# A change to a kernel

A Trainium2 kernel in raw Bass. Each change is traced through the code before it is run; then its result is given, and at the end why.

## The inputs

The reference program's inputs, by name, type and shape:

~~~text
L0_attn_x: float32 [1, 1024, 256]
L0_attn_wq: float32 [256, 256]
L0_attn_wk: float32 [256, 256]
L0_attn_wv: float32 [256, 256]
L0_attn_wo: float32 [256, 256]
L0_ffn_gate_weight: float32 [64, 256]
L0_ffn_w_gate: float32 [64, 256, 96]
L0_ffn_w_up: float32 [64, 256, 96]
L0_ffn_w_down: float32 [64, 96, 256]
~~~

## The kernel

This version passes the check below. Parts that the changes do not touch are left out, as marked.

~~~python
from contextlib import ExitStack
import concourse.bass as bass
from concourse import mybir
F32 = mybir.dt.float32
F32R = mybir.dt.float32r
BF16 = mybir.dt.bfloat16
I32 = mybir.dt.int32
U32 = mybir.dt.uint32
ALU = mybir.AluOpType
ACT = mybir.ActivationFunctionType
AX = mybir.AxisListType
P = 128
N = 1024
D = 256
NT = N // P
DC = D // P
H = 16
DK = D // H
HG = 4
G = H // HG
VW = 32
VC = 20
E = 64
K = 8
I = 96
W_ROW = DC * 2 * I
# ... lines 27 to 29 left out
EG = 4
NG = E // EG
XR = 272
ID, SLOT_AT = D, D + K
XROWS = N * K + 2 * P
SPILL_UNITS = 2 * P
# ... lines 36 to 39 left out
GBUFS = 4
# ... lines 41 to 44 left out
BOUNDED = "the table is made of experts clamped to E - 1"
B_BANKS, PV_BANK, A_BANKS = (0, 1, 2), 3, (5, 6, 7)
RING, GU_BANKS, EXTRA_BANK = (0, 1, 2), (5, 3), 7
# ... lines 48 to 56 stand in the diff
def a_units(i):
    if i < CT:
        low, width = [], (i + 1) * P
    else:
# ... lines 61 to 106 stand in the diff
                    here += units
    return at
def ring_order():
# ... lines 110 to 115 left out
def build(nc, x, cos, sin, w_in, w_out, w_gu, w_down, out):
    ctx = ExitStack()
    with ctx:
        def sb(name, shape, dt=F32):
            return ctx.enter_context(nc.sbuf_tensor(name, shape, dt))
        def sem(name):
            return ctx.enter_context(nc.semaphore(name))
# ... lines 123 to 129 left out
        x_sb = sb("x_sb", [P, NT, D])
        rows_sb = sb("rows", [P, 2 * (EG + 1) * XR + EG * D])
        rows = rows_sb[:, 0:NT * XR].rearrange("p (t d) -> p t d", d=XR)
        w_out_sb = sb("w_out_sb", [P, DC, D])
        ident = sb("ident", [P, P])
        ones = sb("ones", [P, P])
        ident_b = sb("ident_b", [P, P], BF16)
        ones_b = sb("ones_b", [P, P], BF16)
        zero_b = sb("zero_b", [P, P], BF16)
        before_b = sb("before_b", [P, P], BF16)
        base_b = sb("base_b", [P, P], BF16)
        mask_kq = sb("mask_kq", [P, P], BF16)
        fill_b = sb("fill_b", [P, 512], BF16)
# ... lines 143 to 149 left out
        v_aug = sb("v_aug", [P, NT, H, VC])
# ... lines 151 to 154 left out
        att_raw = sb("att_raw", [P, N])
        rec = sb("rec", [P, 4, HG])
        att = sb("att", [P, NT, D])
# ... lines 158 to 166 left out
        w_rank = sb("w_rank", [P, NT, K])
# ... lines 168 to 180 left out
        dst = sb("dst", [P, 4, EG + 1], I32)
        n_i = sb("n_i", [P, 2, E], I32)
        n_e = sb("n_e", [P, E])
        vectors = sb("vectors", [P, 4, E])
        columns = sb("columns", [P, 4])
        unit_at = sb("unit_at", [P, SPILL_UNITS])
# ... lines 187 to 197 stand in the diff
        attT = rows_sb[:, N:2 * N]
        front = ExitStack()
        def front_sb(name, shape, dt=F32):
            return front.enter_context(nc.sbuf_tensor(name, shape, dt))
        cos_sb = front_sb("cos_sb", [P, NT, DK])
        sin_sb = front_sb("sin_sb", [P, NT, DK])
        w_in_sb = front_sb("w_in_sb", [P, DC, WIN])
        xnT = front_sb("xnT", [P, DC, N])
        rope_c = front_sb("rope_c", [P, 2, 2 * D])
# ... lines 207 to 218 stand in the diff
        slot1 = [second.enter_context(nc.sbuf_tensor(name, [P, 2, HG, HALF], F32R)) for name in ("qz1", "kz1")]
        second.close()
        work = sb("work", [P, 2 * 2 * HG * HALF])
# ... lines 222 to 234 left out
        gathered = [work[:, b * K * D:(b + 1) * K * D].rearrange("p (k d) -> p k d", d=D) for b in range(GBUFS)]
# ... lines 236 to 240 left out
        qz = [slot0[0], slot1[0], slot2[0]]
        kz = [slot0[1], slot1[1], slot2[1]]
        ps = ctx.enter_context(nc.psum_tensor("ps", [P, 8, 512], F32))
# ... lines 244 to 252 left out
        s_clear = [sem(f"spare_rows_set{b}") for b in range(SLOTS)]
# ... lines 254 to 269 left out
        s_staged = [[sem(f"heads_staged{b}{c}") for c in range(2)] for b in range(SLOTS)]
        s_ap = sem("a_unit_made")
        s_ad = sem("a_unit_used")
        s_mx = sem("maxima_ready")
        s_neg = sem("negmax_ready")
        s_negd = [[sem(f"negmax_placed{b}{c}") for c in range(2)] for b in range(SLOTS)]
        s_bp = sem("scores_made")
        s_be = sem("probs_ready")
        s_pv = sem("pv_done")
        s_acc = sem("att_out")
        s_att = sem("att_normalised")
        s_aT = sem("att_transposed")
        s_aTe = sem("attT_ready")
        s_op = sem("out_projected")
        s_res = sem("residual_ready")
# ... lines 285 to 302 left out
        s_table = sem("spill_table")
# ... lines 304 to 329 left out
        s_ssc = sem("spill_results_scattered")
        s_sbeg = sem("spill_scatter_begun")
        s_srank = sem("spill_ranks")
# ... lines 333 to 338 stand in the diff
        SPILL_LOADS = 16 * 3 * EG
        CLEARS = (4, 4, 2)
        a_at = attention_order()
        a_order = [unit for units in a_at.values() for unit in units]
        a_no = {unit: n for n, unit in enumerate(a_order)}
        a_before = sum(len(units) for (g, _, _), units in a_at.items() if g < BEFORE_EXPERTS)
        neg_order = [unit[1:] for unit in a_order if unit[0] == "neg"]
        negs_before = sum(unit[0] == "neg" for unit in a_order[:a_before])
        assert len(neg_order) <= negs_before + 2
        ring = ring_order()
# ... lines 349 to 359 stand in the diff
        def ring_bank(kind, n, p):
            return ps[:, RING[ring_no[(kind, n, p)] % len(RING)], :]
        def wait_ring(eng, kind, n, p):
            turn = ring_no[(kind, n, p)] - len(RING)
            if turn >= 0:
                was, m, q = ring[turn]
# ... lines 366 to 379 left out
        def _(sp):
            xv = x.rearrange("(t p) d -> t p d", p=P)
            w_in_rows = w_in.rearrange("(c p) n -> p c n", p=P)
            for t in range(NT):
                sp.dma_start(x_sb[:, t, :], xv[t]).then_inc(s_x[t], 16)
# ... lines 385 to 387 left out
            sp.dma_start(w_out_sb[:, :, :], w_out.rearrange("(c p) n -> p c n", p=P)).then_inc(s_wload, 16)
# ... lines 389 to 393 left out
            def stage(g, c):
                n = slice(c * HALF, (c + 1) * HALF)
                f = D + g * HG * DK
                sp.wait_ge(s_clear[g % SLOTS], CLEARS[g % SLOTS])
                parts = qk_parts[f:f + HG * DK, :, n]
                for r, step, src in ((0, 1, parts), (32, 2, parts[:, 1:2]), (33, 2, parts[:, 0:1])):
                    sp.dma_start(kz[g % SLOTS][r:r // 32 * 32 + 32:step, c, :, :].bitcast(F32),
                                 src.rearrange("(j f) w n -> (f w) j n", j=HG)).then_inc(s_staged[g % SLOTS][c], 16)
                f = g * HG * DK
                for r in (0, 32):
                    sp.dma_start(qz[g % SLOTS][r:r + 2 * DK, c, :, :].bitcast(F32),
                                 qk_parts[f:f + HG * DK, :, n].rearrange("(j f) w n -> (f w) j n", j=HG),
                                 ).then_inc(s_staged[g % SLOTS][c], 16)
            def place_negmax(g, c):
                sp.wait_ge(s_neg, neg_order.index((g, c)) + 1)
                for r, src in ((96, neg_hi), (97, neg_lo)):
                    sp.dma_start(qz[g % SLOTS][r:r + 1, c, :, :].bitcast(F32).rearrange("o h (i q) -> o (h i) q", q=P),
                                 src[:, g % 2, c, :].bitcast(F32)).then_inc(s_negd[g % SLOTS][c], 16)
            for m in range(NT // 2):
                store_parts(m)
                if m == 1:
                    for b in range(2):
                        sp.wait_ge(s_parts[b], 32)
                    stage(0, 0)
# ... lines 418 to 425 stand in the diff
                sp.dma_start(wdn[n % 2][0:I, :], w_down[n].rearrange("i e d -> i (e d)")).then_inc(s_wd[n % 2], 16)
            def registers(table, top):
                _, v = nc.values_load_multi_w_load_instructions(
# ... lines 429 to 431 left out
            def load_rows(n):
                b = n % 2
                at = registers(first_i[0:1, n * EG:(n + 1) * EG], N * K)
                for e in range(EG):
                    sp.dma_start(xe[b][:, e, :], xd[bass.ds(at[e], P), :]).then_inc(s_xm[b], 16)
                for e in range(EG):
                    sp.dma_start(xe[b][e * EXTRA:(e + 1) * EXTRA, EG, :],
# ... lines 439 to 466 stand in the diff
                    n, i = (nc.s_assert_within(v[3 * e + a], 0, top, skip_runtime_bounds_check_because=BOUNDED)
                            for a, top in ((0, NG - 1), (1, EG - 1)))
                    sp.dma_start(wgu[0][:, e * W_ROW:(e + 1) * W_ROW],
                                 w_gu[bass.ds(n, 1), :, bass.ds(i, 1), :].rearrange("a p b w -> (a p) (b w)"),
                                 ).then_inc(s_spill, 16)
                    sp.dma_start(wdn[0][0:I, e * D:(e + 1) * D],
# ... lines 473 to 476 left out
            for n in range(NG):
# ... lines 478 to 495 left out
                if n == NG - 2:
                    sp.wait_ge(s_table, 2)
# ... lines 498 to 507 left out
            for t in range(NT):
                if t >= GBUFS:
                    if t % 2 == 0 and negs_before + t // 2 - 2 < len(neg_order):
                        place_negmax(*neg_order[negs_before + t // 2 - 2])
                    sp.wait_ge(s_sum, t - GBUFS + 1)
                sp.dma_start(gathered[t % GBUFS],
# ... lines 514 to 521 stand in the diff
        def _(pool):
            chained = [0]
            def link(ins):
                chained[0] += 1
                ins.then_inc(s_pchain, 1)
                pool.wait_ge(s_pchain, chained[0])
# ... lines 528 to 532 left out
            def spare_keys(b, w):
                pool.memset(token_half(kz[b], w, 0).bitcast(F32), 1.0).then_inc(s_clear[b], 1)
            spare_keys(0, 0)
            for n, (lo, hi) in enumerate(zip(LN_BATCHES, LN_BATCHES[1:])):
                pool.wait_ge(s_var, hi)
                pool.tensor_tensor(rstd[:, lo:hi], var_eps[:, lo:hi], minus_half[:, lo:hi], ALU.pow).then_inc(s_rstd, 1)
# ... lines 539 to 541 left out
            def constants(n):
                if n == 0:
# ... lines 544 to 547 left out
                    pool.memset(zero_b[:, :], 0.0).then_inc(s_const, 1)
# ... lines 549 to 561 left out
                if n == 3:
                    pool.memset(fill_b[:, :], 0.0).then_inc(s_const, 1)
# ... lines 564 to 575 left out
                if n == 5:
                    pool.memset(v_aug[:, :, :, DK:DK + 1], 1.0).then_inc(s_const, 1)
            def add_choices(t):
                pool.wait_ge(s_chosen, t)
                pool.wait_ge(s_before, t)
                pool.tensor_tensor(chosen_before[:, t, :], chosen_before[:, t - 1, :], chosen[:, t - 1, :],
                                   ALU.add).then_inc(s_before, 1)
# ... lines 583 to 614 left out
            def spill_group(s):
                pool.wait_ge(s_sye, s + 1)
                pool.sem_inc(s_sbeg, 1)
                scatter(yx_sb[0], dst[:, 0, EG:EG + 1], s_ssc)
            spill_group(0)
            pool.wait_ge(s_table, 2)
# ... lines 621 to 623 left out
        def _(act):
# ... lines 625 to 631 left out
            def spare_queries(b, w):
                act.activation(token_half(qz[b], w).rearrange("p (a n) -> p a n", n=512), zeros(64, P, HG),
                               ACT.Copy).then_inc(s_clear[b], 1)
            spare_queries(0, 0)
            spare_queries(0, 1)
            def xT_out(t):
                act.wait_ge(s_xT, t + 1)
                act.activation(xnT[:, :, t * P:(t + 1) * P],
                               ps[:, t % 2, 0:DC * P].rearrange("p (c n) -> p c n", n=P), ACT.Copy).then_inc(s_xTe, 1)
            def v_out(t):
# ... lines 642 to 644 left out
                act.activation(v_aug[:, t, :, 0:DK], bank[:, 0:D].rearrange("p (h c) -> p h c", c=DK),
                               ACT.Copy).then_inc(s_vlog, 1)
            def hi_out(t):
# ... lines 648 to 651 left out
                act.activation(part_hi[:, m % 2, :, t % 2 * P:(t % 2 + 1) * P],
                               ps[:, 6 + t % 2, :].rearrange("p (b n) -> p b n", n=P), ACT.Copy).then_inc(s_hi, 1)
# ... lines 654 to 664 left out
                act.wait_ge(s_parts[b], 64)
            for w in range(2):
                act.activation(token_half(qz[2], w).rearrange("p (a n) -> p a n", n=512), zeros(64, P, HG), ACT.Copy)
# ... lines 668 to 688 stand in the diff
                               scale=0.5).then_inc(s_th, 1)
            def xT_pair(n):
# ... lines 691 to 693 left out
                act.activation(xT[n % 2][:, 0:2, :, 0:P],
                               ring_bank("x", n, 0).rearrange("p (e c n) -> p e c n", e=2, c=DC),
                               ACT.Copy).then_inc(s_Xe[0], 1)
# ... lines 697 to 706 left out
            def spare_result(n):
                act.wait_ge(s_dnx, n + 1)
                act.activation(yx_sb[n % 2], ps[:, EXTRA_BANK, D:2 * D], ACT.Copy).then_inc(s_yxe, 1)
            def spill_group(s):
                act.wait_ge(s_sgu, s + 1)
                act.activation(spill_th, ps[0:I, GU_BANKS[0], 0:2 * EG * EXTRA].rearrange("p (e w n) -> p e w n", e=EG, w=2)
                               [:, :, 0, :], ACT.Tanh, scale=0.5).then_inc(s_sth, 1)
# ... lines 714 to 719 left out
                act.activation(yx_sb[0], ps[:, EXTRA_BANK, D:2 * D], ACT.Copy).then_inc(s_sye, 1)
            def experts():
                xT_pair(0)
                for n in range(NG):
                    if n == 1:
                        act.wait_ge(s_d, 1)
                        act.activation(logits[:, :, :], logits[:, :, :], ACT.Exp).then_inc(s_e, 1)
# ... lines 727 to 734 left out
                act.wait_ge(s_table, 2)
                more = load_more(act)
# ... lines 737 to 753 stand in the diff
                pe.wait_ge(s_xn, t + 1)
                if t >= 2:
                    pe.wait_ge(s_xTe, t - 1)
                for c in range(DC):
                    last = pe.transpose(ps[:, t % 2, c * P:(c + 1) * P], rows[:, t, c * P:(c + 1) * P], ident[:, :])
# ... lines 759 to 808 left out
            def a_free(unit):
                n = a_no[unit]
                if n >= len(A_BANKS):
                    pe.wait_ge(s_ad, n - len(A_BANKS) + 1)
                return a_bank(unit)
# ... lines 814 to 820 stand in the diff
                for n, j in enumerate(heads):
                    last = pe.matmul(bank[:, n * width:(n + 1) * width], head_rows(qz, g, j, i, 96),
                                     kz[g % SLOTS][0:96, lo // HALF, j, 0:width], start=True, stop=True,
                                     skip_group_check=True)
                    if diagonal:
                        last = pe.matmul(bank[:, (n + 1) * width - P:(n + 1) * width], mask_kq[:, :], ident_b[:, :],
                                         start=False, stop=True, skip_group_check=True)
                last.then_inc(s_ap, 1)
            def neg_transpose(g, c):
                bank = a_free(("neg", g, c))
                if c == 1:
                    pe.wait_ge(s_mx, g + 1)
                else:
# ... lines 834 to 874 stand in the diff
                last.then_inc(s_ap, 1)
            def spread_columns(q):
                bank = a_free(("table", q))
                pe.wait_ge(s_ones, 1)
# ... lines 879 to 892 stand in the diff
                    pe.wait_ge(s_xm[n % 2], 16 * EG * (n // 2 + 1))
                wait_ring(pe, "x", n, p)
# ... lines 895 to 938 left out
            def spill_group(s):
# ... lines 940 to 950 left out
                for e in range(EG):
                    for w in range(2):
                        at_bank = (2 * e + w) * EXTRA
                        for c in range(DC):
                            at = e * W_ROW + (2 * c + w) * I
                            last = pe.matmul(ps[0:I, GU_BANKS[0], at_bank:at_bank + EXTRA], wgu[0][:, at:at + I],
                                             xT[0][:, e, c, P:CAP], start=(c == 0), stop=(c == DC - 1),
                                             skip_group_check=True)
                last.then_inc(s_sgu, 1)
                pe.wait_ge(s_sh, s + 1)
                for e in range(EG):
                    last = pe.matmul(ps[EXTRA * e:EXTRA * (e + 1), EXTRA_BANK, D:2 * D], spill_h[:, e, :],
                                     wdn[0][0:I, e * D:(e + 1) * D], start=True, stop=True, skip_group_check=True)
                last.then_inc(s_sdn, 1)
            def experts():
                pe.wait_ge(s_ad, a_before)
# ... lines 967 to 973 stand in the diff
                    if n + 1 < NG:
                        transpose_pair(n + 1, 0)
# ... lines 976 to 983 left out
                pe.wait_ge(s_table, 2)
                more = load_more(pe)
                loop_groups(pe, more, spill_group)
# ... lines 987 to 1024 stand in the diff
        def _(dve):
            chained = [0]
            def link(ins):
                chained[0] += 1
                ins.then_inc(s_vchain, 1)
                dve.wait_ge(s_vchain, chained[0])
            def measure(t):
# ... lines 1032 to 1034 left out
                dve.tensor_scalar(var_eps[:, t:t + 1], moments[:, t, 1:2], EPS, None, ALU.add).then_inc(s_var, 1)
            def normalise(t):
                dve.wait_ge(s_rstd, sum(t >= border for border in LN_BATCHES))
                dve.tensor_scalar(rows[:, t, 0:D], x_sb[:, t, :], moments[:, t, 0:1], rstd[:, t:t + 1],
                                  ALU.subtract, ALU.mult).then_inc(s_xn, 1)
            def rotate(t):
# ... lines 1041 to 1047 left out
                dve.tensor_tensor(rope_c[:, t % 2, :].rearrange("p (h c) -> p h c", c=DK), qk, table(cos_sb),
                                  ALU.mult).then_inc(s_rope, 1)
                for odd in range(2):
                    dve.tensor_tensor(rope_s[:, t % 2, :].rearrange("p (h c) -> p h c", c=DK)[:, :, odd::2],
                                      qk[:, :, 1 - odd::2], table(sin_sb)[:, :, odd::2], ALU.mult).then_inc(s_rope, 1)
            def lo_out(t):
# ... lines 1054 to 1057 left out
                here = slice(t % 2 * P, (t % 2 + 1) * P)
                dve.tensor_tensor(part_lo[:, m % 2, :, here], ps[:, 6 + t % 2, :].rearrange("p (b n) -> p b n", n=P),
                                  part_hi[:, m % 2, :, here].bitcast(F32), ALU.subtract).then_inc(s_lo, 1)
# ... lines 1061 to 1126 left out
            def drops():
# ... lines 1128 to 1143 left out
            def spill_counts():
# ... lines 1145 to 1159 left out
            def spill_units():
# ... lines 1161 to 1168 left out
            def tables(q):
                dve.wait_ge(s_ap, a_no[("table", q)] + 1)
                bank = a_bank(("table", q))
                n = SPILL_UNITS
                if q == 0:
# ... lines 1174 to 1181 left out
                    dve.tensor_tensor(table_gi[0:1, :, 2], bank[0:1, n:2 * n], unit_at[0:1, :], ALU.add).then_inc(s_table, 1)
                else:
# ... lines 1184 to 1188 left out
                    dve.sem_inc(s_table, 1)
                dve.wait_ge(s_table, q + 1)
                dve.sem_inc(s_ad, 1)
            def use_max(g, i, u):
                unit = ("max", g, i, u)
                heads, _, width, diagonal = a_units(i)[u]
                bank = a_bank(unit)[:, 0:len(heads) * width].rearrange("p (h n) -> p h n", n=width)
                here = slice(heads[0], heads[-1] + 1)
                dve.wait_ge(s_ap, a_no[unit] + 1)
                best = mx[:, g % 2, i // CT, here, i % CT] if diagonal else mx_low[:, g % 2, here, i % CT]
                dve.tensor_reduce(best, bank, AX.X, ALU.max).then_inc(s_ad, 1)
                if i == CT and u == len(a_units(i)) - 1:
                    dve.wait_ge(s_ad, a_no[unit] + 1)
                    dve.tensor_tensor(mx[:, g % 2, 1, :, :], mx[:, g % 2, 1, :, :], mx_low[:, g % 2, :, :],
                                      ALU.max).then_inc(s_mx, 1)
            def use_neg(g, c):
                unit = ("neg", g, c)
                dve.wait_ge(s_ap, a_no[unit] + 1)
                if g >= 2:
                    dve.wait_ge(s_negd[g - 2][c], 32)
                bank = a_bank(unit)[0:HG * CT, 0:P]
                link(dve.tensor_scalar(neg_hi[:, g % 2, c, :], bank, -1.0, None, ALU.mult))
                dve.scalar_tensor_tensor(neg_lo[:, g % 2, c, :], bank, -1.0, neg_hi[:, g % 2, c, :].bitcast(F32),
                                         ALU.mult, ALU.subtract).then_inc(s_neg, 1)
                dve.wait_ge(s_neg, neg_order.index((g, c)) + 1)
                dve.sem_inc(s_ad, 1)
            def use_post(g, q):
                unit = ("post", g, q)
                dve.wait_ge(s_ap, a_no[unit] + 1)
                bank = a_bank(unit).rearrange("p (t h c) -> p t h c", h=HG, c=VW)
                link(dve.reciprocal(rec[:, :, :].rearrange("p t (h a) -> p t h a", a=1), bank[:, :, :, DK:DK + 1]))
                dve.tensor_tensor(
                    att[:, 4 * q:4 * q + 4, g * HG * DK:(g + 1) * HG * DK].rearrange("p t (h c) -> p t h c", c=DK),
                    bank[:, :, :, 0:DK],
                    rec[:, :, :].rearrange("p t (h a) -> p t h a", a=1).to_broadcast([P, 4, HG, DK]),
# ... lines 1224 to 1238 stand in the diff
                if n >= 1:
                    dve.wait_ge(s_dn, 2 * n + p - 1)
                    dve.wait_ge(s_dnx, n)
                bank = gate_up_banks(p)
                dve.scalar_tensor_tensor(sg[p][:, :, :], th[p][:, :, :], 1.0, bank[:, :, 0:CAP],
                                         ALU.add, ALU.mult).then_inc(s_sg, 1)
                dve.wait_ge(s_sg, n * 2 + p + 1)
                dve.tensor_tensor(hh[p][:, :, :], sg[p][:, :, :], bank[:, :, CAP:2 * CAP], ALU.mult).then_inc(s_h, 1)
# ... lines 1247 to 1258 left out
            def address(n):
# ... lines 1260 to 1269 left out
                dve.tensor_tensor(dst[:, n % 4, :], rank[:, :], drop[:, n, :], ALU.add).then_inc(s_dst, 1)
            def spill_group(s):
# ... lines 1272 to 1283 left out
                dve.tensor_reduce(rank[:, EG:EG + 1], later[:, EG, :], AX.X, ALU.add).then_inc(s_srank, 1)
                dve.wait_ge(s_srank, s * 3 + 2)
                dve.tensor_tensor(rank[:, EG:EG + 1], rank[:, EG:EG + 1], xe[0][:, EG, ID:ID + 1],
                                  ALU.add).then_inc(s_srank, 1)
                dve.wait_ge(s_srank, s * 3 + 3)
                dve.tensor_tensor(dst[:, 0, EG:EG + 1], rank[:, EG:EG + 1], drop_now[:, 0:1], ALU.add).then_inc(s_sdst, 1)
# ... lines 1290 to 1293 left out
                dve.scalar_tensor_tensor(spill_sg, spill_th, 1.0, bank[:, :, 0, :], ALU.add, ALU.mult).then_inc(s_ssg, 1)
                dve.wait_ge(s_ssg, s + 1)
                dve.tensor_tensor(spill_h, spill_sg, bank[:, :, 1, :], ALU.mult).then_inc(s_sh, 1)
            def experts():
# ... lines 1298 to 1300 left out
                for n in range(NG):
# ... lines 1302 to 1311 left out
                    if 3 <= n < 3 + K:
                        weights_of_rank(n - 3, 0)
                        weights_of_rank(n - 3, 1)
                spill_group(0)
# ... lines 1316 to 1351 stand in the diff
    from concourse.bass_utils import run_bass_kernel_spmd
    f32 = np.float32
    inv = (f32(10000.0) ** (-(np.arange(0, DK, 2, dtype=f32) / f32(DK)))).astype(f32)
    ang = (np.arange(N, dtype=f32)[:, None] * inv).astype(f32)
    cos = np.repeat(np.cos(ang), 2, axis=1).astype(f32)
    sin = np.repeat(np.sin(ang), 2, axis=1).astype(f32) * np.tile(np.array([-1, 1], f32), DK // 2)
# ... lines 1358 to 1375 left out
~~~

## The check

Each version is built for the chip and then run in the instruction-level simulator with its race detector on. The run must end, and the outputs must be finite and agree with the reference within bounds. A version can fail by a data race, a semaphore race, a deadlock, NaN or inf, wrong values, a read of memory that it has not written, or a refusal by the build. The simulator fills memory that was never written with NaN and refuses most reads of bytes that still belong to an earlier tile. The race detector takes semaphore waits and drains, with what follows from them, as order. Queue order serves between TensorE's matmuls and transposes, except in the row-tile case below; on another engine it does not order a compute instruction's write after an earlier compute instruction's read, whatever the distance. It also counts as data races, when nothing orders them, two engines on one PSUM bank and 32-partition quadrant, reads included; two matmuls from different row tiles of one tiling mode into one bank and quadrant; and two Pool instructions in which different Q7 cores both read or both write the same 16 partitions, the cores being counted from each operand's start partition. A wait on an engine's compute instruction covers its earlier compute instructions. Most reads of SBUF or PSUM bytes last written under another tensor's name are refused, padding included.

## Change 1, to the kernel above

~~~diff
--- before.py
+++ after.py
@@ -48,9 +48,11 @@
 HALF = N // 2
 CT = NT // 2
 SLOTS = 3
-AHEAD = HG * 12
-FIRST_STEPS = 6
-OUT_START = 12
+STEPS = [(0, kt) for kt in reversed(range(CT))] + [(1, kt) for kt in reversed(range(NT))]
+NS = len(STEPS)
+MAXIMA_AT = ((-1, NS, 68), (0, CT, 176), (0, NS, 296), (1, NS, 464), (2, NS, 576))
+SUMS_FROM = 16
+OUT_START, LAST_OUT = 14, 36
 NEG_LAG = 2
 STAGE_DMAS = 5
 BEFORE_EXPERTS = 2
@@ -61,46 +63,51 @@
         low, width = [((j,), 0, HALF, False) for j in range(HG)], (i + 1 - CT) * P
     heads = min(HG, HALF // width)
     return low + [(tuple(range(j, j + heads)), HALF if i >= CT else 0, width, True) for j in range(0, HG, heads)]
-def halves(kt):
-    return [(max(kt * P, lo), lo + HALF) for lo in (0, HALF) if kt * P < lo + HALF]
+def queries(step):
+    half, kt = STEPS[step]
+    return max(kt * P, half * HALF), (half + 1) * HALF
 def attention_order():
     stream = []
     for g in range(G):
-        tiles = list(reversed(range(NT)))
-        if g == 0:
-            tiles = tiles[CT:] + tiles[:CT]
+        tiles = list(reversed(range(CT))) + list(reversed(range(CT, NT)))
         for n, i in enumerate(tiles):
             units = a_units(i)
             for u, (heads, _, width, _) in enumerate(units):
                 stream.append((len(heads) * width // P, [("max", g, i, u)]))
                 if u == min(NEG_LAG, len(units) - 1) and n == CT:
-                    stream.append((0, [("neg", g, tiles[0] // CT)]))
-                if u == NEG_LAG and n == 0 and g > 1:
-                    stream.append((0, [("neg", g - 1, 0)]))
-        if g in (0, G - 1):
-            stream.append((0, [("neg", g, tiles[-1] // CT)]))
-    group_work = HG * NT * (NT + 1) // 2
+                    stream.append((0, [("neg", g, 0)]))
+                if u == min(NEG_LAG, len(units) - 1) and n == 0 and g > 0:
+                    stream.append((0, [("neg", g - 1, 1)]))
+        if g == G - 1:
+            stream.append((0, [("neg", g, 1)]))
+    weight = [(queries(step)[1] - queries(step)[0] + queries(step - 1)[1] - queries(step - 1)[0]) // P
+              for step in range(NS)]
     at, taken = {}, 0
     for g in range(-1, G + 1):
-        weight = [step + 1 + (step or (NT if g > 0 else 0)) for step in range(NT)]
-        for step in range(NT):
+        for step in range(NS):
             for j in range(HG):
                 here = at[(g, step, j)] = []
-                if step == 1 and j == HG - 1 and g >= 1:
-                    here += [("post", g - 1, q) for q in range(2)]
-                if (g, step, j) == (0, 7, 3):
+                if (step, j) == (7, HG - 1) and 0 <= g < G:
+                    here += [("post", g, 0)]
+                if (step, j) == (3, HG - 1) and g >= 1:
+                    here += [("post", g - 1, 1)]
+                if (g, step, j) == (1, 5, 3):
                     here += [("table", q) for q in range(2)]
-                if g == G - 1 and step * HG + j >= OUT_START:
-                    n = step * HG + j - OUT_START
-                    here += [("att", n)] if n < NT else []
-                    here += [("out", n - 1)] if 1 <= n <= NT else []
-                if g < 0:
-                    first = HG * CT * (CT + 1) // 2
-                    share = first * (j + 1) // HG if step == 0 else \
-                        first + (group_work + AHEAD - first) * min(step, FIRST_STEPS) // FIRST_STEPS
-                else:
-                    share = group_work * (g + 1) + AHEAD + group_work * (
-                        sum(weight[:step]) * HG + weight[step] * (j + 1)) // (sum(weight) * HG)
+                if g == G - 1:
+                    for c, start, count in ((0, OUT_START, NT), (1, LAST_OUT, CT)):
+                        n = step * HG + j - start
+                        here += [("att", c, n)] if 0 <= n < count else []
+                        here += [("out", c, n - 1)] if 1 <= n <= count else []
+                marks = [((m, e), units) for m, e, units in MAXIMA_AT]
+                now = (g, step + 1)
+                share = MAXIMA_AT[-1][2]
+                for (at_0, units_0), (at_1, units_1) in zip([((-1, 0), 0)] + marks, marks):
+                    if at_0 < now <= at_1 or (at_0[1] == NS and (at_0[0] + 1, 0) < now <= at_1):
+                        first = at_0[1] if at_0[0] == at_1[0] else 0
+                        span = sum(weight[first:at_1[1]]) * HG
+                        done = sum(weight[first:step]) * HG + weight[step] * (j + 1)
+                        share = units_0 + (units_1 - units_0) * done // span
+                        break
                 while stream and (taken < share or stream[0][0] == 0):
                     work, units = stream.pop(0)
                     taken += work
@@ -187,11 +194,6 @@
         steps_f = sb("steps_f", [P, SPILL_TURNS])
         steps_i = sb("steps_i", [P, 1], I32)
         att_flat = att[:, :, :].rearrange("p t d -> p (t d)")
-        spread = att_flat[:, 0:3 * SPILL_UNITS]
-        inside = att_flat[:, 3 * SPILL_UNITS:4 * SPILL_UNITS]
-        rest = att_flat[:, 4 * SPILL_UNITS:5 * SPILL_UNITS]
-        picked = att_flat[:, 5 * SPILL_UNITS:6 * SPILL_UNITS].rearrange("p (v e) -> p v e", e=E)
-        table_e = att_flat[0:1, 6 * SPILL_UNITS:7 * SPILL_UNITS].bitcast(I32)
         table_gi = sb("table_gi", [1, SPILL_UNITS, 3], I32)
         chosen_before = att_flat[:, 0:NT * E // 2].bitcast(BF16).rearrange("p (t e) -> p t e", e=E)
         attT_first = rows_sb[:, 0:N]
@@ -207,12 +209,18 @@
         rope_s = front_sb("rope_s", [P, 2, 2 * D])
         qk_rot = front_sb("qk_rot", [P, 2, 2 * D])
         front.close()
-        probs = sb("probs", [P, 2, HG, N])
-        probs_flat = probs[:, :, :, :].rearrange("p b h n -> p (b h n)")
+        probs = sb("probs", [P, 2, HG, HALF])
+        g_second = sb("gate_up_second", [P, EG * W_ROW])
+        d_second = sb("down_second", [P, EG * D])
+        spread = g_second[:, 0:3 * SPILL_UNITS]
+        inside = g_second[:, 3 * SPILL_UNITS:4 * SPILL_UNITS]
+        rest = g_second[:, 4 * SPILL_UNITS:5 * SPILL_UNITS]
+        picked = g_second[:, 5 * SPILL_UNITS:6 * SPILL_UNITS].rearrange("p (v e) -> p v e", e=E)
+        table_e = d_second[0:1, 0:SPILL_UNITS].bitcast(I32)
         g_first = sb("gate_up_first", [P, EG * W_ROW])
         xe_size = (EG + 1) * XR
-        wgu = [g_first[:, :], probs_flat[:, 0:EG * W_ROW]]
-        wdn = [rows_sb[:, 2 * xe_size:2 * xe_size + EG * D], probs_flat[:, EG * W_ROW:EG * W_ROW + EG * D]]
+        wgu = [g_first[:, :], g_second[:, :]]
+        wdn = [rows_sb[:, 2 * xe_size:2 * xe_size + EG * D], d_second[:, :]]
         xe = [rows_sb[:, b * xe_size:(b + 1) * xe_size].rearrange("p (e d) -> p e d", d=XR) for b in range(2)]
         slot0 = [sb("qz0", [P, 2, HG, HALF], F32R), sb("kz0", [P, 2, HG, HALF], F32R)]
         second = ExitStack()
@@ -333,6 +341,7 @@
         s_sdst = sem("spill_addressed")
         s_g = [sem(f"results_gathered{b}") for b in range(GBUFS)]
         s_sum = sem("ranks_summed")
+        s_rsum = sem("rank_added")
         s_comb = sem("token_tile_combined")
         s_out = sem("stored")
         CONSTS = 11
@@ -349,11 +358,8 @@
         ring_no = {turn: n for n, turn in enumerate(ring)}
         def a_bank(unit):
             return ps[:, A_BANKS[a_no[unit] % len(A_BANKS)], :]
-        b_order = [(g, kt, j, lo) for g in range(G) for kt in reversed(range(NT)) for j in range(HG)
-                   for lo, _ in halves(kt)]
-        b_numbers = {unit: n for n, unit in enumerate(b_order)}
-        def b_no(g, kt, j, lo=None):
-            return b_numbers[(g, kt, j, halves(kt)[-1][0] if lo is None else lo)]
+        def b_no(g, step, j):
+            return (g * NS + step) * HG + j
         def head_rows(tile, g, j, tile_no, rows_):
             c, t = divmod(tile_no, CT)
             return tile[g % SLOTS][0:rows_, c, j, t * P:(t + 1) * P]
@@ -418,8 +424,8 @@
             for b in range(2):
                 sp.wait_ge(s_parts[b], 64)
             stage(0, 1)
+            stage(1, 0)
             stage(1, 1)
-            stage(1, 0)
             def load_gate_up(n):
                 sp.dma_start(wgu[n % 2], w_gu[n].rearrange("p e w -> p (e w)")).then_inc(s_wg[n % 2], 16)
             def load_down(n):
@@ -439,28 +445,24 @@
                                  xd[bass.ds(at[e] + P, EXTRA), :]).then_inc(s_xx[b], 16)
             place_negmax(*neg_order[0])
             load_gate_up(0)
+            stage(2, 0)
             stage(2, 1)
-            stage(2, 0)
-            def stage_last():
-                sp.wait_ge(s_bp, b_no(0, 0, HG - 1) + 1)
-                stage(3, 1)
-                stage(3, 0)
-            place_negmax(*neg_order[1])
-            for g, c in neg_order[2:negs_before]:
-                if (g, c) == (2, 1):
-                    stage_last()
+            for g, c in neg_order[1:4]:
                 place_negmax(g, c)
-            if (2, 1) not in neg_order[2:negs_before]:
-                stage_last()
+            sp.wait_ge(s_bp, b_no(0, NS - 1, HG - 1) + 1)
+            stage(SLOTS, 0)
+            stage(SLOTS, 1)
             sp.wait_ge(s_scat, 16 * NT * K)
             sp.wait_ge(s_first, 1)
             sp.wait_ge(s_filled, 16)
             load_rows(0)
             load_down(0)
             load_rows(1)
-            sp.wait_ge(s_pv, BEFORE_EXPERTS * NT)
+            sp.wait_ge(s_table, 2)
             load_gate_up(1)
             load_down(1)
+            for g, c in neg_order[4:negs_before]:
+                place_negmax(g, c)
             def load_spill(s):
                 v = registers(table_gi[0:1, bass.ds(s * EG, EG), :], N * K)
                 for e in range(EG):
@@ -514,8 +516,11 @@
                              yd[t * P * K:(t + 1) * P * K, :].rearrange("(p k) d -> p k d", k=K),
                              ).then_inc(s_g[t % GBUFS], 16)
             for t in range(NT):
-                sp.wait_ge(s_res, t // 2 + 1)
                 sp.wait_ge(s_comb, t + 1)
+                if t < CT:
+                    sp.wait_ge(s_ad, a_no[("out", 1, t)] + 1)
+                else:
+                    sp.wait_ge(s_res, (t - CT) // 2 + 1)
                 sp.dma_start(out.rearrange("(t p) d -> t p d", p=P)[t], x_sb[:, t, :]).then_inc(s_out, 16)
             sp.wait_ge(s_out, 16 * NT)
         @block.gpsimd
@@ -668,21 +673,19 @@
                 act.activation(token_half(kz[2], w).rearrange("p (a n) -> p a n", n=512), zeros(64, P, HG),
                                ACT.Copy, bias=1.0).then_inc(s_clear[2], 1)
             def exps(g, step, j):
-                kt = NT - 1 - step
-                if step >= 2 or g > 0:
-                    act.wait_ge(s_pv, g * NT + step - 1)
-                for lo, hi in halves(kt):
-                    n = b_no(g, kt, j, lo)
-                    act.wait_ge(s_bp, n + 1)
-                    act.activation(probs[:, step % 2, j, lo:hi],
-                                   ps[:, B_BANKS[n % len(B_BANKS)], lo % HALF:(hi - 1) % HALF + 1],
-                                   ACT.Exp, scale=DK ** -0.5).then_inc(s_be, 1)
-            def att_out(g):
-                act.wait_ge(s_pv, (g + 1) * NT)
+                if (g, step) > (0, 1):
+                    act.wait_ge(s_pv, g * NS + step - 1)
+                lo, hi = queries(step)
+                n = b_no(g, step, j)
+                act.wait_ge(s_bp, n + 1)
+                act.activation(probs[:, step % 2, j, lo % HALF:HALF],
+                               ps[:, B_BANKS[n % len(B_BANKS)], lo % HALF:HALF],
+                               ACT.Exp, scale=DK ** -0.5).then_inc(s_be, 1)
+            def att_out(g, q):
+                act.wait_ge(s_pv, g * NS + (CT, NS)[q])
                 if g >= 1:
-                    act.wait_ge(s_ap, a_no[("post", g - 1, 1)] + 1)
-                act.activation(att_raw[:, :], ps[:, PV_BANK:PV_BANK + 2, :].rearrange("p a b -> p (a b)"),
-                               ACT.Copy).then_inc(s_acc, 1)
+                    act.wait_ge(s_ap, a_no[("post", g - 1, q)] + 1)
+                act.activation(att_raw[:, q * HALF:(q + 1) * HALF], ps[:, PV_BANK + q, :], ACT.Copy).then_inc(s_acc, 1)
             def tanh(n, p, width):
                 act.wait_ge(s_gu, n * 2 + p + 1)
                 act.activation(th[p][:, :, 0:width], gate_up_banks(p)[:, :, 0:width], ACT.Tanh,
@@ -737,17 +740,18 @@
                 loop_groups(act, more, spill_group)
             for g in range(G):
                 if g == BEFORE_EXPERTS:
-                    att_out(g - 1)
+                    att_out(g - 1, 1)
                     experts()
-                for step in range(NT):
+                for step in range(NS):
                     for j in range(HG):
                         exps(g, step, j)
-                    if g > 0 and step == 0 and g != BEFORE_EXPERTS:
-                        att_out(g - 1)
-            att_out(G - 1)
-            for q in range(2):
-                act.wait_ge(s_aT, q + 1)
-                act.activation(attT[:, q * HALF:(q + 1) * HALF], ps[:, q, :], ACT.Copy).then_inc(s_aTe, 1)
+                    if step == 1 and g > 0 and g != BEFORE_EXPERTS:
+                        att_out(g - 1, 1)
+                    if step == CT + 1:
+                        att_out(g, 0)
+            att_out(G - 1, 1)
+            act.wait_ge(s_aT, 1)
+            act.activation(attT[:, HALF:N], ps[:, 0, :], ACT.Copy).then_inc(s_aTe, 1)
         @block.tensor
         def _(pe):
             def x_transpose(t):
@@ -814,7 +818,7 @@
             def max_scores(g, i, u):
                 heads, lo, width, diagonal = a_units(i)[u]
                 if u == 0:
-                    for c in range(1 if g == 0 and i < CT else 2):
+                    for c in range(1 if i < CT else 2):
                         pe.wait_ge(s_staged[g % SLOTS][c], 16 * STAGE_DMAS * (g // SLOTS + 1))
                     pe.wait_ge(s_clear[g % SLOTS], CLEARS[g % SLOTS])
                 bank = a_free(("max", g, i, u))
@@ -834,41 +838,36 @@
                     pe.wait_ge(s_ad, a_no[("max", g, 0, 0)] + 1)
                 pe.transpose(bank[0:HG * CT, 0:P], mx[:, g % 2, c, :, :].rearrange("p h i -> p (h i)"),
                              ident[:, :]).then_inc(s_ap, 1)
-            def scores(g, kt, j):
-                for lo, hi in halves(kt):
-                    n = b_no(g, kt, j, lo)
-                    if n >= len(B_BANKS):
-                        pe.wait_ge(s_be, n - len(B_BANKS) + 1)
-                    a, b = lo % HALF, (hi - 1) % HALF + 1
-                    bank = ps[:, B_BANKS[n % len(B_BANKS)], :]
-                    last = pe.matmul(bank[:, a:b], head_rows(kz, g, j, kt, P), qz[g % SLOTS][:, lo // HALF, j, a:b],
-                                     start=True, stop=True, skip_group_check=True)
-                    if lo == kt * P:
-                        last = pe.matmul(bank[:, a:a + P], ident_b[:, :], mask_kq[:, :], start=False, stop=True,
-                                         skip_group_check=True)
-                    last.then_inc(s_bp, 1)
-            def pv(g, step, half):
-                kt = NT - 1 - step
-                if half == 0:
-                    pe.wait_ge(s_be, b_no(g, kt, HG - 1) + 1)
-                    if step == 0:
-                        if g >= 1:
-                            pe.wait_ge(s_acc, g)
-                        for b in range(2):
-                            pe.matmul(ps[:, PV_BANK + b, :], zero_b[:, :], fill_b[:, :], start=True, stop=True)
-                ranges = halves(kt)
-                last = None
-                if half == 0 or len(ranges) == 2:
-                    lo, hi = ranges[-1 - half]
-                    for j in range(HG):
-                        last = pe.matmul(ps[VW * j:VW * j + VC, PV_BANK + lo // HALF, lo % HALF:(hi - 1) % HALF + 1],
-                                         v_aug[:, kt, g * HG + j, :], probs[:, step % 2, j, lo:hi],
-                                         start=False, stop=True, skip_group_check=True)
-                if half == len(ranges) - 1:
-                    last.then_inc(s_pv, 1)
+            def scores(g, step, j):
+                half, kt = STEPS[step]
+                lo, hi = queries(step)
+                n = b_no(g, step, j)
+                if n >= len(B_BANKS):
+                    pe.wait_ge(s_be, n - len(B_BANKS) + 1)
+                a = lo % HALF
+                bank = ps[:, B_BANKS[n % len(B_BANKS)], :]
+                last = pe.matmul(bank[:, a:HALF], head_rows(kz, g, j, kt, P), qz[g % SLOTS][:, half, j, a:HALF],
+                                 start=True, stop=True, skip_group_check=True)
+                if lo == kt * P:
+                    last = pe.matmul(bank[:, a:a + P], ident_b[:, :], mask_kq[:, :], start=False, stop=True,
+                                     skip_group_check=True)
+                last.then_inc(s_bp, 1)
+            def pv(g, step):
+                half, kt = STEPS[step]
+                lo, hi = queries(step)
+                pe.wait_ge(s_be, b_no(g, step, HG - 1) + 1)
+                if step in (0, CT):
+                    if g >= 1:
+                        pe.wait_ge(s_acc, 2 * (g - 1) + half + 1)
+                    pe.matmul(ps[:, PV_BANK + half, :], zero_b[:, :], fill_b[:, :], start=True, stop=True)
+                for j in range(HG):
+                    last = pe.matmul(ps[VW * j:VW * j + VC, PV_BANK + half, lo % HALF:HALF],
+                                     v_aug[:, kt, g * HG + j, :], probs[:, step % 2, j, lo % HALF:HALF],
+                                     start=False, stop=True, skip_group_check=True)
+                last.then_inc(s_pv, 1)
             def post(g, q):
                 bank = a_free(("post", g, q))
-                pe.wait_ge(s_acc, g + 1)
+                pe.wait_ge(s_acc, 2 * g + q + 1)
                 for t in range(4):
                     last = pe.transpose(bank[:, t * P:(t + 1) * P], att_raw[:, (4 * q + t) * P:(4 * q + t + 1) * P],
                                         ident[:, :])
@@ -879,14 +878,14 @@
                 pe.wait_ge(s_spread, 1)
                 lo, hi = ((0, 2 * SPILL_UNITS), (2 * SPILL_UNITS, 3 * SPILL_UNITS))[q]
                 pe.matmul(bank[:, 0:hi - lo], ones[:, :], spread[:, lo:hi], start=True, stop=True).then_inc(s_ap, 1)
-            def att_transpose(t):
-                bank = a_free(("att", t))
-                pe.wait_ge(s_att, 4)
-                pe.transpose(bank[:, 0:P], att[:, t, 0:P], ident[:, :]).then_inc(s_ap, 1)
-            def out_first(t):
-                bank = a_free(("out", t))
-                pe.wait_ge(s_ad, a_no[("att", t)] + 1)
-                pe.matmul(bank[:, 0:D], attT_first[:, t * P:(t + 1) * P], w_out_sb[:, 0, :],
+            def att_transpose(c, t):
+                bank = a_free(("att", c, t))
+                pe.wait_ge(s_att, (4, 2 * G - 1)[c])
+                pe.transpose(bank[:, 0:P], att[:, t, c * P:(c + 1) * P], ident[:, :]).then_inc(s_ap, 1)
+            def out_part(c, t):
+                bank = a_free(("out", c, t))
+                pe.wait_ge(s_ad, a_no[("att", c, t)] + 1)
+                pe.matmul(bank[:, 0:D], (attT_first, attT)[c][:, t * P:(t + 1) * P], w_out_sb[:, c, :],
                           start=True, stop=True).then_inc(s_ap, 1)
             def transpose_pair(n, p):
                 if p == 0:
@@ -967,7 +966,7 @@
                 transpose_pair(0, 0)
                 transpose_pair(0, 1)
                 transpose_spare(0)
-                pe.wait_ge(s_acc, BEFORE_EXPERTS)
+                pe.wait_ge(s_acc, 2 * BEFORE_EXPERTS)
                 for n in range(NG):
                     gate_up(n, 0)
                     gate_up(n, 1)
@@ -987,38 +986,34 @@
                 pe.wait_ge(s_ye, 2 * NG)
                 pe.wait_ge(s_sye, more * TURN + 1)
             make = {"max": max_scores, "neg": neg_transpose, "post": post, "table": spread_columns,
-                    "att": att_transpose, "out": out_first}
+                    "att": att_transpose, "out": out_part}
             for g in range(-1, G + 1):
                 if g == BEFORE_EXPERTS:
-                    for half in range(2):
-                        pv(g - 1, NT - 1, half)
+                    pv(g - 1, NS - 1)
                     experts()
-                for step in range(NT):
-                    kt = NT - 1 - step
-                    if step == 0 and 0 <= g < G:
-                        pe.wait_ge(s_negd[g % SLOTS][1], 32 * (g // SLOTS + 1))
-                    if kt == CT - 1 and 0 <= g < G:
-                        pe.wait_ge(s_negd[g % SLOTS][0], 32 * (g // SLOTS + 1))
+                for step in range(NS):
+                    half, kt = STEPS[step]
+                    if step in (0, CT) and 0 <= g < G:
+                        pe.wait_ge(s_negd[g % SLOTS][half], 32 * (g // SLOTS + 1))
                     if step == 0 and g == 0:
                         pe.wait_ge(s_smap, 1)
                     for j in range(HG):
                         if 0 <= g < G:
-                            scores(g, kt, j)
+                            scores(g, step, j)
                         for kind, *what in a_at[(g, step, j)]:
                             make[kind](*what)
-                        if j % 2 == 1 and 0 <= g < G and step >= 1:
-                            pv(g, step - 1, j // 2)
-                        if j % 2 == 1 and g >= 1 and g != BEFORE_EXPERTS and step == 0:
-                            pv(g - 1, NT - 1, j // 2)
-            for q in range(2):
-                pe.wait_ge(s_att, 2 * (G - 1) + q + 1)
-                for t in range(CT):
-                    last = pe.transpose(ps[:, q, t * P:(t + 1) * P], att[:, q * CT + t, P:2 * P], ident[:, :])
-                last.then_inc(s_aT, 1)
-            for m in range(NT // 2):
-                pe.wait_ge(s_aTe, m // 2 + 1)
+                        if j == 1 and 0 <= g < G and step >= 1:
+                            pv(g, step - 1)
+                        if j == 1 and g >= 1 and g != BEFORE_EXPERTS and step == 0:
+                            pv(g - 1, NS - 1)
+            pe.wait_ge(s_att, 2 * G)
+            for t in range(CT):
+                last = pe.transpose(ps[:, 0, t * P:(t + 1) * P], att[:, CT + t, P:2 * P], ident[:, :])
+            last.then_inc(s_aT, 1)
+            pe.wait_ge(s_aTe, 1)
+            for m in range(CT // 2):
                 for t in (2 * m, 2 * m + 1):
-                    last = pe.matmul(ps[:, 2 + m, t % 2 * D:(t % 2 + 1) * D], attT[:, t * P:(t + 1) * P],
+                    last = pe.matmul(ps[:, 1 + m, t % 2 * D:(t % 2 + 1) * D], attT[:, (CT + t) * P:(CT + t + 1) * P],
                                      w_out_sb[:, 1, :], start=True, stop=True)
                 last.then_inc(s_op, 1)
         @block.vector
@@ -1224,15 +1219,17 @@
                     ALU.mult).then_inc(s_att, 1)
                 dve.wait_ge(s_att, 2 * g + q + 1)
                 dve.sem_inc(s_ad, 1)
-            def use_att(t):
-                unit = ("att", t)
-                if t == 0:
+            def use_att(c, t):
+                unit = ("att", c, t)
+                if (c, t) == (0, 0):
                     dve.wait_ge(s_scat, 16 * NT * K)
                 dve.wait_ge(s_ap, a_no[unit] + 1)
-                dve.tensor_copy(attT_first[:, t * P:(t + 1) * P], a_bank(unit)[:, 0:P]).then_inc(s_ad, 1)
-            def use_out(t):
-                unit = ("out", t)
+                dve.tensor_copy((attT_first, attT)[c][:, t * P:(t + 1) * P], a_bank(unit)[:, 0:P]).then_inc(s_ad, 1)
+            def use_out(c, t):
+                unit = ("out", c, t)
                 dve.wait_ge(s_ap, a_no[unit] + 1)
+                if c == 1:
+                    dve.wait_ge(s_comb, t + 1)
                 dve.tensor_tensor(x_sb[:, t, :], a_bank(unit)[:, 0:D], x_sb[:, t, :], ALU.add).then_inc(s_ad, 1)
             def hidden(n, p):
                 dve.wait_ge(s_th, n * 2 + p + 1)
@@ -1316,36 +1313,37 @@
                 dve.wait_ge(s_table, 2)
                 more = load_more(dve)
                 loop_groups(dve, more, spill_group)
-            def combine(t):
-                dve.wait_ge(s_g[t % GBUFS], 16 * (t // GBUFS + 1))
-                for k in range(K):
-                    last = dve.scalar_tensor_tensor(x_sb[:, t, :], gathered[t % GBUFS][:, k, :], w_rank[:, t, k:k + 1],
-                                                    x_sb[:, t, :], ALU.mult, ALU.add)
-                    link(last)
-                dve.sem_inc(s_sum, 1)
-                dve.sem_inc(s_comb, 1)
-            prepare = {(0, 0): drops, (0, 3): spill_counts, (0, 4): spill_units}
-            combine_at = {(2 + (3 + t) // NT, (3 + t) % NT): t for t in range(NT)}
+            def sum_rank(t, k):
+                if k == 0:
+                    dve.wait_ge(s_g[t % GBUFS], 16 * (t // GBUFS + 1))
+                if t or k:
+                    dve.wait_ge(s_rsum, t * K + k)
+                last = dve.scalar_tensor_tensor(x_sb[:, t, :], gathered[t % GBUFS][:, k, :], w_rank[:, t, k:k + 1],
+                                                x_sb[:, t, :], ALU.mult, ALU.add)
+                last.then_inc(s_rsum, 1)
+                if k == K - 1:
+                    dve.wait_ge(s_rsum, t * K + K)
+                    dve.sem_inc(s_sum, 1)
+                    dve.sem_inc(s_comb, 1)
+            prepare = {(0, 5): drops, (0, 9): spill_counts, (1, 2): spill_units}
             use = {"att": use_att, "out": use_out, "table": tables, "max": use_max, "neg": use_neg, "post": use_post}
             for g in range(-1, G + 1):
                 if g == BEFORE_EXPERTS:
                     experts()
-                for step in range(NT):
+                for step in range(NS):
                     for j in range(HG):
                         for kind, *what in a_at[(g, step, j)]:
                             use[kind](*what)
+                        turn = ((g - BEFORE_EXPERTS) * NS + step) * HG + j - SUMS_FROM
+                        if 0 <= turn < NT * K:
+                            sum_rank(turn // K, turn % K)
                     if (g, step) in prepare:
                         prepare[(g, step)]()
-                    if (g, step) in combine_at:
-                        combine(combine_at[(g, step)])
             dve.wait_ge(s_ad, len(a_order))
-            for m in range(NT // 2):
+            for m in range(CT // 2):
                 dve.wait_ge(s_op, m + 1)
-                two = x_sb[:, 2 * m:2 * m + 2, :].rearrange("p t d -> p (t d)")
-                dve.tensor_tensor(two, ps[:, 2 + m, :], two, ALU.add).then_inc(s_res, 1)
-            dve.wait_ge(s_res, NT // 2)
-            for t in range(len(combine_at), NT):
-                combine(t)
+                two = x_sb[:, CT + 2 * m:CT + 2 * m + 2, :].rearrange("p t d -> p (t d)")
+                dve.tensor_tensor(two, ps[:, 1 + m, :], two, ALU.add).then_inc(s_res, 1)
 def kernel(**inputs):
     import numpy as np
     import concourse.bacc as bacc
~~~

### Trace

1. Hunks in order.
 - Constants: `STEPS` has 4 + 8 = 12 (half, kt) pairs. New: `NS`, `MAXIMA_AT`, `SUMS_FROM = 16`, `OUT_START, LAST_OUT = 14, 36`.
 - `attention_order`: tile order, neg places, post at (g,7,3) and (g+1,3,3), tables at (1,5,3), att/out units now keyed (c, t).
 - `spread`, `inside`, `rest`, `picked` and `table_e` move from `att_flat` into the new `g_second` and `d_second`; `probs` is halved.
 - New semaphore `s_rsum`; `b_no` becomes a formula.
 - SP: stage order, negmax order, `s_table` before `load_gate_up(1)`, output waits.
 - ACT: `exps`, `att_out(g, q)`, one final `attT` copy.
 - PE: `scores`, `pv`, `post`, `out_part`, tail.
 - DVE: `use_att`, `use_out`, `sum_rank`, prepare places, tail.

2. Space. `probs` goes from 32768 to 16384 bytes per partition. `g_second` adds 4·384·4 = 6144 and `d_second` adds 4096. The region shrinks by 6144 bytes. `g_first` now starts at 26624 from the region's base, and `slot0` at 32768. With `WIN` unprinted the front's end is not certain, but 3·256+64 columns would give 28160, below `slot0`. `g_first` would then lie on the end of `qk_rot`. Its first load follows `sp.wait_ge(s_parts[b], 64)`, which follows the transposes that read `qk_rot`. That closes it.

3. `g_second` reuse. `load_gate_up(1)` overwrites `spread`. PE reads `spread` in `spread_columns`, DVE waits for `s_ap` in `tables`, and `s_table` reaches 2 only after q = 1. SP waits `s_table, 2`. The inner lines of `tables` are left out; the printed order holds.

4. Maxima schedule. Each group has 4·36 = 144 work, 576 in all. neg(0,0) is emitted at 40+12 = 52, under 68. neg(0,1) is emitted at 144+12 = 156, under the 176 due before step 4, where PE waits `s_negd[0][1]`. neg(1,0) is emitted at 196, within group 0. neg(1,1) is emitted at 300, just past 296, so early in group 1 and before its step 4. SP places these, then waits for `b_no(0, NS-1, 3)` and stages group 3, whose maxima start at work 432, in group 1. No cycle appears. At group 2's last step the share is 576, so group 3 holds no max or neg unit.

5. PV. `pv(g, 3)` is issued at step 4, so `att_out(g, 0)` waiting `g*12+4` after step 5 is met. `pv(g-1, 11)` comes at step 0 or before the experts, so `att_out(g-1, 1)` is met too. `s_acc` counts 2g+q+1 in order. For `step in (0, CT)` with g ≥ 1, the wait 2(g-1)+half+1 covers the previous group's `att_out` of that bank. Probs buffer `step % 2` is guarded by s_pv ≥ g·12+step-1. Clean.

6. att overlay. post(0,0) now writes `att` at (0,7), over `chosen_before`. Its last PE readers come before the attention units, and DVE waits a later `s_ap`. `spill_counts` runs at (0,9); its body is left out and decides nothing here.

7. `x_sb` now has two interleaved DVE writers in group 3. Let pos = step·4 + j.
 - `("out", 0, n-1)` with n = pos-14 puts `use_out(0, t)` at pos 15+t.
 - `turn = ((g-2)*12 + step)*4 + j - 16` = 32+pos for g = 3.
 - Sum trips: turn 0 is at g = 2, step 4, j = 0; turn 47 = (5,7) at pos 15; turn 63 = (7,7) at pos 31.
 - Question: do both touch one tile while it is partly summed?

8. First trip: pos 15 has `use_out(0, 0)`; tile 0 was finished in group 2, and later `wait_ge(s_rsum, ...)` covers it. Tile 5: the sum ends at pos 15 with `dve.wait_ge(s_rsum, t * K + K)`, and out 5 is at pos 20. Closed. Tile 7: out 7 is at pos 22 and the sum starts at pos 24 with a wait on s_rsum 56, the increment of (6,7) at pos 23. That instruction follows `use_out(0, 7)`, so it covers it. Closed.

9. Tile 6. pos 20 is turn 52 = (6,4). pos 21 first runs its units att 7 and out 6, then turn 53 = (6,5). The DVE order is:
 - `sum_rank(6, 4)`: waits s_rsum ≥ 52, reads and writes `x_sb[:, 6, :]`, raises s_rsum to 53.
 - `use_att(0, 7)`: waits s_ap, copies.
 - `use_out(0, 6)`: waits s_ap, then `dve.tensor_tensor(x_sb[:, t, :], a_bank(unit)[:, 0:D], x_sb[:, t, :], ALU.add)`.
 - `sum_rank(6, 5)`: waits s_rsum ≥ 53, reads and writes `x_sb[:, 6, :]`.
 Does any wait order (6,4) before `use_out(0, 6)`? The only new wait sits under `if c == 1:`, so it is skipped.

10. Could the s_ap wait carry it through PE? Number att 6 = m and out 5 = m+1 (both pos 20), att 7 = m+2 and out 6 = m+3 (both pos 21). `out_part(0, 6)` waits s_ad ≥ m+1 from `a_free`, and again ≥ m+1 for att 6. DVE uses att 6 at pos 20 before `sum_rank(6, 4)`, so this does not cover it. att 7's `a_free` needs only s_ad ≥ m. PE's `scores` and `pv` wait on ACT's `s_be`, whose chain has `s_pv` and `s_bp`. post(2,1) is at pos 15 and post(3,0) at pos 31. `att_transpose` waits s_att ≥ 4, long past. The gather of tile 6 waits for s_sum ≥ 3. No path covers it.

11. The other direction also stays open: `sum_rank(6, 5)` waits s_rsum ≥ 53, already given by (6,4), while `use_out(0, 6)` increments s_ad, which DVE does not wait for there. So its write of tile 6 is not ordered before the next read. The Trainium skill's VectorE page says the DRAIN does not make a same-engine read-after-write safe and that a semaphore is needed; the check likewise denies queue order for a write after an earlier read.

12. Remaining places. `use_out(1, t)` at pos 37 to 40 waits `s_comb`. The tail waits `s_ad` for all units, then adds banks 1 and 2 into tiles 4 to 7, all summed by pos 31. Stores of t < 4 wait `s_ad` of out(1, t); stores of t ≥ 4 wait `s_res` 1 and 2. `attT` lies over `xe`, whose users finished with the experts; parts of that chain are left out.

13. Weighing: no deadlock, space or numeric fault was found earlier. The unordered accesses to `x_sb[:, 6, :]` between `sum_rank(6, 4)`, `use_out(0, 6)` and `sum_rank(6, 5)` follow from fixed positions, so they stand on every schedule. The forecast is a data race reported in group 3, step 5.

Verdict before the run: it fails with a data race (chance of passing: 8 in 100).

### Result

The version failed with a data race.

~~~text
RaceCondition: Single-core race (core 0)
READ(x_sb) without proper synchronization with prior op WRITE(x_sb) which is DVE instruction #618, but this READ is only synchronized with DVE instructions through #616.
Prior Instruction I-7144 : DVE TensorScalarPtr wait:S[rank_added]>=52 out=[dt.float32@x_sb_set+1536:[[2048, 128], [1, 256]]] in=[dt.float32@work_set+5120:[[8192, 128], [1, 256]], dt.float32@w_rank_set+52:[[64, 128], [1, 1]], dt.float32@x_sb_set+1536:[[2048, 128], [1, 256]]] op0=AluOpType.mult reverse0=False op1=AluOpType.add reverse1=False apply_transpose=False is_tensor_scalar_addr=False is_scalar_tensor_tensor=True is_tensor_tensor_scan=False negate_second_output=False  update:S[rank_added]++1
Current Instruction I-7148 : DVE TensorTensor wait:S[a_unit_made]>=183 out=[dt.float32@x_sb_set+1536:[[2048, 128], [1, 256]]] in=[dt.float32@ps_set+3584:[[4096, 128], [1, 256]], dt.float32@x_sb_set+1536:[[2048, 128], [1, 256]]] op=AluOpType.add  update:S[a_unit_used]++1
~~~

## Trying a fix

Step 9 found it: I-7144, `rank_added` >= 52, is `sum_rank(6, 4)`, writing `x_sb` from 1536, tile 6. I-7148, `a_unit_made` >= 183, is `use_out(0, 6)`. It needs `s_rsum` at 53; `sum_rank(6, 5)` then needs that unit's `s_ad` increment, the open direction of step 11.

~~~diff
--- before.py
+++ after.py
@@ -1231,5 +1231,8 @@
                 if c == 1:
                     dve.wait_ge(s_comb, t + 1)
+                else:
+                    dve.wait_ge(s_rsum, (G - 1 - BEFORE_EXPERTS) * NS * HG + OUT_START + 1 + t - SUMS_FROM)
                 dve.tensor_tensor(x_sb[:, t, :], a_bank(unit)[:, 0:D], x_sb[:, t, :], ALU.add).then_inc(s_ad, 1)
+                dve.wait_ge(s_ad, a_no[unit] + 1)
             def hidden(n, p):
                 dve.wait_ge(s_th, n * 2 + p + 1)
~~~

The new count is 48 + 15 + t - 16 = 47 + t, exactly the sums issued before `use_out(0, t)`, so 53 for tile 6 and never above 54. The trailing wait needs only increments DVE has already issued, so neither wait can deadlock, and it orders the write before `sum_rank(6, 5)`. No space or schedule changes. The remaining risk is a fault after group 3, step 5, in the `attT` reuse or the tail, which the first run never reached. Chance of passing: 86 in 100.

The patched version passed the check.

The run confirms that the two waits satisfy the race detector and that the outputs agree in the simulator; the patched version was not run on a chip. It cures the fault and gives up none of the change. Both waits also stand where tile 6 is not touched, for instance the trailing wait after `use_out(1, t)`, so they add a little more order than the fault needs. No run tested either wait alone.

## Why change 1 failed

The rule that decides the case is the check's, and the message applies it: on DVE, queue order does not make a read see an earlier write, so a wait or a drain has to cover it. Before the change none was missing. `combine(t)` put each of its sums through `link`, which waits before the next, and the last, tile 7, stood at group 3, step 2. The first `use_out` came at step 3, so no tile was partly summed when it was projected.

On a chip the reported pair has `use_att(0, 7)` between, and the Trainium skill's VectorE page measured that one intervening DVE op removes stale reads. The second pair is consecutive and unprotected, but the page measured scalar and tail reads, not this full-width one. Harm is unsettled; not run.

The trace in hindsight. Steps 7, 9 and 10 decided it: the position arithmetic, the missing wait for `c == 0`, and the PE path that ends at `use_att(0, 6)`.

Step 11 is too strong in "that a semaphore is needed". The page lists a semaphore, one intervening DVE op or strict ordering as each removing the staleness, and `use_att(0, 7)` intervenes in the reported pair. The second race in step 11, `use_out(0, 6)` to `sum_rank(6, 5)`, was not reported; the patched version closes it with the trailing `s_ad` wait.

Steps 2, 3, 6 and 12 rested partly on left-out lines (`WIN`, the full body of `tables`, the body of `spill_counts`, the expert chain). The patched version keeps those places and passes, which settles them for the simulator only.

To carry over. When a read-modify-write chain on a DVE tile is split into steps interleaved with another in-place update of that tile, compute which tile each stands on at every position, and check that a wait or a drain, on that access or on an earlier instruction of the queue, orders each access after the last one of the other chain on that tile, in both directions. A partly done tile is where such order is most easily missing, but a finished tile and one not yet begun need it too.
